# A change to a kernel

A Trainium2 kernel in Tile for eight cores. Each change is traced through the code before it is run; then its result is given, and at the end why.

## The inputs

From the reference program:

~~~python
kernel_name = 'mk_xattn_seq_d1_seqx_r4_c5e457'
~~~

The reference program's inputs, by name, type and shape, before any split over the cores:

~~~text
x: bfloat16 [4, 512, 512]
ctx_2048: bfloat16 [4, 64, 512]
mask_Bx1xSxS2_ff0: bfloat16 [4, 1, 512, 64]
L0_xattn_Wq: bfloat16 [512, 512]
L0_xattn_bq: bfloat16 [512]
L0_xattn_Wk: bfloat16 [512, 128]
L0_xattn_bk: bfloat16 [128]
L0_xattn_Wv: bfloat16 [512, 128]
L0_xattn_bv: bfloat16 [128]
L0_xattn_Wo: bfloat16 [512, 512]
L0_xattn_bo: bfloat16 [512]
L0_xattn_gamma: bfloat16 [512]
L0_xattn_beta: bfloat16 [512]
~~~

## The kernel

This version passes the check below.

~~~python
from concourse import bass, mybir
from concourse.libnrt import ArmIdentity, get_dma_mask_from_physical
BF16 = mybir.dt.bfloat16
F32 = mybir.dt.float32
ALU = mybir.AluOpType
ACT = mybir.ActivationFunctionType
AX = mybir.AxisListType
ET = mybir.EngineType
N_ARMS = 256
P = 128
H = 512
NK = 4
NC = 4
S = 64
R = 2
HD = 16
G = 4
EPS = 1e-6
PW = 34
ORDER = """
bkbq warm cT@0 bvdma sel kid0 warm2 xT0@1 cTe xTe0 xT1@0 kid1 gm kn@2 xTe1 kne cTd mT@3 mTe bq@1 bqe
kps@4 kse0 kse1 Q0_0@2 qo0_0_0 qo0_0_1 va kd0_0 kd1_0 Q1_0@1 qo1_0_1 kd0_1 kd1_1 Q0_1@4 row0_0 kd0_2
kd1_2 V@2 row1_0 ve0 qo0_1_0 S1@3 qo1_0_0 K1@0 row1_1 qo0_1_1 S0@5 row0_1 mx1 Q1_1@6 nb1 qo1_1_1
S5@1 qo1_1_0 S2@3 S3@4 S4@7 mx0 ve1 mx2 N1 K0@2 nb0 mx3 N0 S7@3 K2@6 nb2 N2 ex1 PV1@4 ex0 PV0@4 nw1
mx4 nb3 K3@7 N3 K4@2 mx7 nb4 N4 ex2 ex3 xb0 nr1 mx5 nb7 ex4 K7@4 N7 ex7 PV2@7 PV3@7 nr3 S6@1 nx1
K5@6 nb5 AT0_01@2 ae0_01 PV4@3 nx3 N5 YI0@7 PV7@4 mx6 nr7 AT0_23@2 Y0_01 ex5 xb1 nx7 PV5@3 nr5
ae0_23 nb6 nw5 nx5 Y0_23 bn0 K6@2 N6 ex6 ag0 ln0 YI1@3 AT1_3@6 tt0 AT1_01@6 PV6@4 ae1_01 ae1_3 Y1_01
nr6 nx6 AT1_2@6 Y1_3 le0 out0 ae1_2 Y1_2 bn1 ag1 ln1 le1 tt1 out1
"""
def input_shard_spec():
    ab = ("core_a", "core_b")
    return {
        "x": (ab, "hbm", None),
        "ctx_2048": (ab, None, None),
        "mask_Bx1xSxS2_ff0": (ab, None, "hbm", None),
    }
def _rank0_of(arm):
    base = int(arm) - int(arm) % 8
    for k in range(base, base + 8):
        other = ArmIdentity(k, n=N_ARMS)
        if other.logical % 8 == 0:
            return other
    raise AssertionError
def _mask(src, dst):
    return get_dma_mask_from_physical(int(src) % 128, int(dst) % 128)
def _links(src, dst):
    return (src.pa.pnc // 2) ^ (dst.pa.pnc // 2)
def kernel(tc, ins, outs):
    nc = tc.nc
    out = outs[0].rearrange("b (h r p) d -> (b h) r p d", h=2, r=R, p=P)
    x = ins["x"][0].rearrange("(r p) d -> p r d", p=P)
    ctx = ins["ctx_2048"][0]
    mask = ins["mask_Bx1xSxS2_ff0"][0, 0].rearrange("(r p) s -> p r s", p=P)
    Wq = ins["L0_xattn_Wq"].rearrange("(p k) n -> p k n", k=NK)
    Wk = ins["L0_xattn_Wk"].rearrange("(p k) n -> p k n", k=NK)
    Wv = ins["L0_xattn_Wv"].rearrange("(p k) n -> p k n", k=NK)
    Wo = ins["L0_xattn_Wo"].rearrange("(k p) n -> p k n", k=NK)
    PE, DVE, ACTE, POOL, SP = ET.PE, ET.DVE, ET.Activation, ET.Pool, ET.SP
    lo, hi = slice(0, S), slice(S, P)
    with (
        tc.sbuf_pool(name="sb", bufs=1) as sb,
        tc.psum_pool(name="ps", bufs=1) as ps,
    ):
        def tile(name, shape, dtype=BF16):
            return sb.tile([P] + list(shape), dtype, name=name)
        ctx_sb = sb.tile([S, H], BF16, name="ctx_sb")
        x_sb = tile("x_sb", [R, H])
        m_sb = tile("m_sb", [R, S])
        wk_sb = tile("wk_sb", [NK, P])
        wv_sb = tile("wv_sb", [NK, P])
        wq_sb = [tile(f"wq{i}", [NK, 256]) for i in range(2)]
        wo_sb = tile("wo_sb", [NK, H])
        brow = tile("brow", [H + 2 * P])
        bo_b = tile("bo_b", [H])
        xb = tile("xb", [R, H])
        gam = tile("gam", [H])
        bet = tile("bet", [H])
        ident = tile("ident", [P])
        ones = tile("ones", [P])
        zero = tile("zero", [P])
        gm = tile("gm", [G], F32)
        gmi = tile("gmi", [P], F32)
        gmb = tile("gmb", [G, S])
        eps = tile("eps", [1], F32)
        sel = tile("sel", [8, G, HD])
        bk_r = brow[:, 0:P]
        bq_r = brow[:, P:P + H]
        bv_r = brow[:, P + H:2 * P + H]
        QM = [tile(f"QM{i}", [NC, R, P]) for i in range(2)]
        KM = [tile(f"KM{i}", [NC, G, S]) for i in range(2)]
        VA = tile("VA", [8, PW])
        cT = tile("cT", [NK, 2, S])
        kn = tile("kn", [S])
        k_sb = tile("k_sb", [NC, S])
        mT = tile("mT", [R, P])
        xT = tile("xT", [NK, R, P])
        bq = tile("bq", [NC], F32)
        y_sb = [tile(f"y{r}", [H]) for r in range(R)]
        an = [tile(f"an{r}", [H]) for r in range(R)]
        aT = [tile(f"aT{r}", [NK, P]) for r in range(R)]
        rec = [tile(f"rec{r}", [NC, 8], F32) for r in range(R)]
        gath = [tile(f"gath{r}", [7, H]) for r in range(R)]
        def row(name):
            return ins[name][:].unsqueeze(0)
        turn = {}
        def bank(name, b, dtype=F32, n=512):
            turn[name] = ps.tile([P, n], dtype, tag=f"b{b}", bufs=1, name=name)
            return turn[name]
        def mm(*args, **kw):
            nc.tensor.matmul(*args, **kw)
        def warm(n):
            for _ in range(n):
                mm(turn["wu"][:], zero[:], zero[:, 0:1].to_broadcast([P, 512]), start=True, stop=True)
        def c_transpose(b):
            t = bank("cT", b, BF16, 1024)
            for k in range(NK):
                nc.tensor.transpose(t[:, k * S:(k + 1) * S], ctx_sb[:, k::NK], ident[0:S, 0:S])
        def c_out():
            nc.vector.tensor_copy(cT[:, :, 0, :], turn["cT"][:, 0:NK * S].rearrange("p (k s) -> p k s", k=NK))
        def c_twice():
            nc.gpsimd.tensor_copy(cT[:, :, 1, :], cT[:, :, 0, :])
        def x_transpose(b, r):
            t = bank(f"xT{r}", b, BF16, 1024)
            for k in range(NK):
                nc.tensor.transpose(t[:, k * P:(k + 1) * P], x_sb[:, r, k::NK], ident[:])
        def x_out(r):
            nc.scalar.copy(xT[:, :, r, :], turn[f"xT{r}"][:, 0:H].rearrange("p (k n) -> p k n", k=NK))
        def kn_mm(b):
            o = bank("kn", b)[:, 0:S]
            for k in range(NK):
                mm(o, wk_sb[:, k, :], cT[:, k, 0, :], start=(k == 0), stop=False)
            mm(o, bk_r, ones[:, 0:S], start=False, stop=True)
        def kn_out():
            nc.vector.tensor_copy(kn[:], turn["kn"][:, 0:S])
        def k_mm(b):
            o = bank("kps", b)
            for c in range(NC):
                mm(
                    o[:, c * S:(c + 1) * S], sel[:, 2 * c:2 * c + 2].rearrange("p a g d -> p (a g d)"), kn[:],
                    start=True, stop=True,
                )
        def k_out(c0, c1):
            nc.vector.tensor_copy(
                k_sb[:, c0:c1].rearrange("p c s -> p (c s)"), turn["kps"][:, c0 * S:c1 * S])
        def k_ident(i):
            h = (hi, lo)[i]
            nc.vector.tensor_copy(
                KM[i][h].rearrange("p c g s -> p (c g) s"), ident[h, h].unsqueeze(1).to_broadcast([S, NC * G, S]))
        def k_diag(i, c0, n):
            h = (lo, hi)[i]
            nc.vector.tensor_tensor(
                KM[i][h, c0:c0 + n], k_sb[h, c0:c0 + n].unsqueeze(2).to_broadcast([S, n, G, S]),
                gmb[h].unsqueeze(1).to_broadcast([S, n, G, S]), op=ALU.mult,
            )
        def group_mask():
            nc.vector.tensor_copy(gmi[:], ident[:])
            nc.vector.tensor_reduce(
                gm[:], gmi[:].rearrange("p (h g d) -> p g h d", h=2, g=G), axis=AX.XY, op=ALU.max,
            )
            nc.vector.tensor_scalar(
                gmb[:], gm[:].unsqueeze(2).to_broadcast([P, G, S]), 0.25, None, op0=ALU.mult,
            )
        def m_transpose(b):
            t = bank("mT", b, BF16, 1024)
            for r in range(R):
                for h in (lo, hi):
                    nc.tensor.transpose(t[h, r * P:(r + 1) * P], m_sb[:, r], ident[:])
        def m_out():
            nc.scalar.copy(mT[:].rearrange("p r n -> p (r n)"), turn["mT"][:, 0:R * P])
        def mask_rows(eng, i, r):
            h = (hi, lo)[i]
            eng.tensor_copy(QM[i][h, :, r, :], mT[h, r].unsqueeze(1).to_broadcast([S, NC, P]))
        def bq_mm(b):
            o = bank("bq", b)
            for c in range(NC):
                mm(o[:, c:c + 1], bq_r[:, c * P:(c + 1) * P], ones[:, 0:1], start=True, stop=True)
        def bq_out():
            nc.scalar.copy(bq[:], turn["bq"][:, 0:NC])
        def q_mm(b, r, p):
            t = bank(f"q{r}_{p}", b)
            for c in (2 * p, 2 * p + 1):
                o = t[:, (c % 2) * P:(c % 2 + 1) * P]
                for k in range(NK):
                    mm(
                        o, wq_sb[p][:, k, (c % 2) * P:(c % 2 + 1) * P], xT[:, k, r, :],
                        start=(k == 0), stop=(r == 1 and k == NK - 1),
                    )
                if r == 0:
                    mm(o, bq_r[:, c * P:(c + 1) * P], ones[:], start=False, stop=True)
        def q_out(r, p, i):
            h = (lo, hi)[i]
            t = turn[f"q{r}_{p}"]
            if r == 0:
                nc.scalar.copy(QM[i][h, 2 * p:2 * p + 2, 0, :], t[h, 0:2 * P].rearrange("p (c n) -> p c n", c=2))
            else:
                for c in (2 * p, 2 * p + 1):
                    nc.scalar.activation(
                        QM[i][h, c, 1, :], t[h, (c % 2) * P:(c % 2 + 1) * P], ACT.Identity, bias=bq[h, c:c + 1])
        def v_mm(b):
            o = bank("v", b)[:, 0:P]
            for k in range(NK):
                mm(o, cT[:, k].rearrange("p a s -> p (a s)"), wv_sb[:, k, :], start=(k == 0), stop=False)
            mm(o, ones[:], bv_r, start=False, stop=True)
        def v_out(i):
            h = (lo, hi)[i]
            nc.vector.tensor_copy(
                VA[h, :, i * HD:(i + 1) * HD], turn["v"][h, 0:P].rearrange("p (k d) -> p k d", d=HD))
        nm, nmb, pT = {}, {}, {}
        def s_mm(b, n):
            r, c = divmod(n, NC)
            t = bank(f"s{n}", b)
            for i in range(2):
                mm(
                    t[:, i * 256:(i + 1) * 256], QM[i][:, c, r, :],
                    KM[i][:, c].rearrange("p g s -> p (g s)"), start=True, stop=True,
                )
        def s_max(n):
            nm[n] = sb.tile([P, 8], BF16, name=f"nm{n}")
            nc.vector.tensor_reduce(
                nm[n][:], turn[f"s{n}"][:].rearrange("p (h s) -> p h s", s=S), axis=AX.X, op=ALU.max, negate=True)
        def spread(n):
            nmb[n] = sb.tile([P, 8, S], BF16, name=f"nmb{n}")
            nc.gpsimd.tensor_copy(nmb[n][:], nm[n][:].unsqueeze(2).to_broadcast([P, 8, S]))
        def t_qk(b, n):
            r, c = divmod(n, NC)
            t = bank(f"t{n}", b)
            for j in range(4):
                i, pr = j // 2, j % 2
                mm(
                    t[:, j * P:(j + 1) * P],
                    KM[i][:, c, 2 * pr:2 * pr + 2].rearrange("p g s -> p (g s)"), QM[i][:, c, r, :],
                    start=(j == 0), stop=False,
                )
        def t_max(n):
            for j in range(4):
                mm(
                    turn[f"t{n}"][:, j * P:(j + 1) * P], nmb[n][:, 2 * j:2 * j + 2].rearrange("p h s -> p (h s)"),
                    ident[:], start=False, stop=(j == 3),
                )
        def t_exp(n):
            pT[n] = sb.tile([P, 4, P], BF16, name=f"pT{n}")
            nc.scalar.activation(pT[n][:].rearrange("p j n -> p (j n)"), turn[f"t{n}"][:], ACT.Exp)
        def pv_mm(b, n):
            r, c = divmod(n, NC)
            name = f"pv{n // 2}"
            if name not in turn:
                bank(name, b)
            for j in range(4):
                at = ((c % 2) * 4 + j) * PW
                mm(turn[name][:, at:at + PW], pT[n][:, j, :], VA[:, 2 * c + j // 2, :], start=True, stop=True)
        def heads(n, w):
            r, c = divmod(n, NC)
            c0 = c + 1 - w
            at = (c0 % 2) * 4 * PW
            v = turn[f"pv{n // 2}"][:, at:at + 4 * w * PW].rearrange("p (j w) -> p j w", w=PW)
            rc = rec[r][:, c0:c0 + w].rearrange("p c h -> p (c h)").rearrange("p (j h) -> p j h", h=2)
            o = an[r][:, c0 * P:(c0 + w) * P].rearrange("p (j h d) -> p j h d", j=4 * w, h=2)
            return v[:, :, 0:32].rearrange("p j (h d) -> p j h d", h=2), v[:, :, 32:34], rc, o
        wide = {}
        def inverse(n, w):
            _, sums, rc, _ = heads(n, w)
            nc.vector.reciprocal(rc, sums)
        def pv_out(n):
            wide[n] = sb.tile([P, 8, 2, HD], F32, name=f"w{n}")
            nc.scalar.copy(wide[n][:], heads(n, 2)[0])
        def norm(n, w):
            v, _, rc, o = heads(n, w)
            eng = nc.vector
            if n in wide:
                v, eng = wide[n][:], nc.gpsimd
            eng.tensor_tensor(o, v, rc.unsqueeze(3).to_broadcast([P, 4 * w, 2, HD]), op=ALU.mult)
        def x_bias(r):
            nc.vector.tensor_tensor(xb[:, r], x_sb[:, r], bo_b[:], op=ALU.add)
        def y_init(b, r):
            mm(bank(f"y{r}", b)[:], ident[:], xb[:, r, :], start=True, stop=False)
        def a_transpose(b, r, ks):
            name = f"a{r}"
            if name not in turn:
                bank(name, b, BF16, 1024)
            for k in ks:
                nc.tensor.transpose(turn[name][:, k * P:(k + 1) * P], an[r][:, k * P:(k + 1) * P], ident[:])
        def a_out(eng, r, ks):
            k0, k1 = ks[0], ks[-1] + 1
            eng(aT[r][:, k0:k1].rearrange("p k n -> p (k n)"), turn[f"a{r}"][:, k0 * P:k1 * P])
        left = {r: NK for r in range(R)}
        def y_mm(r, ks):
            for k in ks:
                left[r] -= 1
                mm(turn[f"y{r}"][:], aT[r][:, k, :], wo_sb[:, k, :], start=False, stop=(left[r] == 0))
        st = [sb.tile([P, 6], F32, name=f"st{r}") for r in range(R)]
        mv = [sb.tile([P, 2], F32, name=f"mv{r}") for r in range(R)]
        rs = [sb.tile([P, 1], F32, name=f"rs{r}") for r in range(R)]
        tt = [sb.tile([P, H], F32, name=f"tt{r}") for r in range(R)]
        def ln_ln(r):
            nc.scalar.activation(rs[r][:], mv[r][:, 1:2], ACT.Ln, bias=eps[:])
        def ln_rstd(r):
            nc.scalar.activation(rs[r][:], rs[r][:], ACT.Exp, scale=-0.5)
        def ln_t(r):
            nc.vector.scalar_tensor_tensor(
                tt[r][:], turn[f"y{r}"][:], mv[r][:, 0:1], gam[:], op0=ALU.subtract, op1=ALU.mult)
        def ln_out(r):
            nc.vector.scalar_tensor_tensor(y_sb[r][:], tt[r][:], rs[r][:], bet[:], op0=ALU.mult, op1=ALU.add)
        def selector():
            nc.gpsimd.tensor_copy(
                sel[:], ident[:].rearrange("p (a d) -> p a d", d=HD).unsqueeze(2).to_broadcast([P, 8, G, HD]))
        def v_ones():
            nc.gpsimd.memset(VA[:], 0.0)
            nc.gpsimd.memset(VA[0:S, :, 32:33], 1.0)
            nc.gpsimd.memset(VA[S:P, :, 33:34], 1.0)
        def digits(t):
            return [int(d) for d in t]
        stages = {
            "bkbq": lambda: (
                nc.gpsimd.dma_start(bk_r[0:1], row("L0_xattn_bk")), nc.gpsimd.dma_start(bq_r[0:1], row("L0_xattn_bq"))),
            "bvdma": lambda: nc.gpsimd.dma_start(bv_r[0:1], row("L0_xattn_bv")),
            "sel": selector, "va": v_ones, "gm": group_mask,
            "warm": lambda: warm(4), "warm2": lambda: warm(1),
            "cT": c_transpose, "cTe": c_out, "cTd": c_twice, "kn": kn_mm, "kne": kn_out, "kps": k_mm,
            "kse0": lambda: k_out(0, 1), "kse1": lambda: k_out(1, NC), "mT": m_transpose, "mTe": m_out,
            "bq": bq_mm, "bqe": bq_out, "V": v_mm,
        }
        for r in range(R):
            stages |= {
                f"xT{r}": lambda b, r=r: x_transpose(b, r), f"xTe{r}": lambda r=r: x_out(r),
                f"xb{r}": lambda r=r: x_bias(r), f"YI{r}": lambda b, r=r: y_init(b, r),
                f"bn{r}": lambda r=r: nc.vector.bn_stats(st[r][:], turn[f"y{r}"][:]),
                f"ag{r}": lambda r=r: nc.vector.bn_aggr(mv[r][:], st[r][:]),
                f"ln{r}": lambda r=r: ln_ln(r), f"le{r}": lambda r=r: ln_rstd(r),
                f"tt{r}": lambda r=r: ln_t(r), f"out{r}": lambda r=r: ln_out(r),
            }
            for p in range(2):
                stages[f"Q{r}_{p}"] = lambda b, r=r, p=p: q_mm(b, r, p)
                for i in range(2):
                    stages[f"qo{r}_{p}_{i}"] = lambda r=r, p=p, i=i: q_out(r, p, i)
            for g in ("01", "23", "0", "1", "2", "3"):
                stages[f"AT{r}_{g}"] = lambda b, r=r, g=g: a_transpose(b, r, digits(g))
                stages[f"ae{r}_{g}"] = lambda r=r, g=g: a_out(nc.scalar.copy, r, digits(g))
                stages[f"aev{r}_{g}"] = lambda r=r, g=g: a_out(nc.vector.tensor_copy, r, digits(g))
                stages[f"Y{r}_{g}"] = lambda r=r, g=g: y_mm(r, digits(g))
        for i in range(2):
            stages |= {f"kid{i}": lambda i=i: k_ident(i), f"ve{i}": lambda i=i: v_out(i)}
            for c, n in enumerate((1, 1, 2)):
                stages[f"kd{i}_{c}"] = lambda i=i, c=c, n=n: k_diag(i, c, n)
            for r in range(R):
                stages[f"row{i}_{r}"] = lambda i=i, r=r: mask_rows(nc.gpsimd, i, r)
                stages[f"rowv{i}_{r}"] = lambda i=i, r=r: mask_rows(nc.vector, i, r)
        for n in range(R * NC):
            w = 1 if n >= R * NC - 2 else 2
            stages |= {
                f"S{n}": lambda b, n=n: s_mm(b, n), f"mx{n}": lambda n=n: s_max(n), f"nb{n}": lambda n=n: spread(n),
                f"K{n}": lambda b, n=n: t_qk(b, n), f"N{n}": lambda n=n: t_max(n), f"ex{n}": lambda n=n: t_exp(n),
                f"PV{n}": lambda b, n=n: pv_mm(b, n), f"nr{n}": lambda n=n, w=w: inverse(n, w),
                f"nw{n}": lambda n=n: pv_out(n), f"nx{n}": lambda n=n, w=w: norm(n, w),
            }
        with tc.manual_schedule():
            nc.vector.memset(brow[:, 0:P], 0.0)
            nc.sync.dma_start(ctx_sb[:], ctx)
            nc.sync.dma_start(x_sb[:], x)
            nc.sync.dma_start(wk_sb[:], Wk)
            nc.sync.dma_start(m_sb[:], mask)
            nc.sync.dma_start(wq_sb[0][:], Wq[:, :, 0:256])
            nc.sync.dma_start(wq_sb[1][:], Wq[:, :, 256:512])
            nc.sync.dma_start(wv_sb[:], Wv)
            nc.sync.dma_start(bo_b[:], ins["L0_xattn_bo"][:].partition_broadcast(P))
            nc.sync.dma_start(wo_sb[:], Wo)
            nc.sync.dma_start(gam[:], ins["L0_xattn_gamma"][:].partition_broadcast(P))
            nc.sync.dma_start(bet[:], ins["L0_xattn_beta"][:].partition_broadcast(P))
            nc.scalar.preload_act_table_set("natural_log_exp_and_others")
            nc.vector.memset(zero[:], 0.0)
            nc.vector.memset(brow[:, P:], 0.0)
            nc.vector.memset(ones[:], 1.0)
            nc.vector.memset(eps[:], EPS)
            nc.gpsimd.memset(ident[:], 1.0)
            nc.gpsimd.affine_select(
                out=ident[:], in_=ident[:], pattern=[[-1, P]], compare_op=ALU.is_equal,
                fill=0.0, base=0, channel_multiplier=1,
            )
            bank("wu", 7)
            for step in ORDER.split():
                name, _, b = step.partition("@")
                stages[name](*([int(b)] if b else []))
        with tc.collective(
            replica_groups=[list(range(8))], shared_outs=[g[:] for g in gath], sems=7 * R,
        ) as cc:
            for arm in tc.SwitchCoreId([POOL, SP], n=N_ARMS):
                rank = arm.logical % 8
                root = _rank0_of(arm)
                if rank:
                    for r in range(R):
                        cc.remote_dma(
                            gath[r][:, rank - 1, :], y_sb[r][:], remote_sem=cc.sems[r * 7 + rank - 1],
                            pid=root.pa.pnc, routing_id=root.pa.rid, dma_engine_mask=_mask(arm, root),
                        )
                else:
                    base = int(arm) - int(arm) % 8
                    others = [ArmIdentity(k, n=N_ARMS) for k in range(base, base + 8) if k != int(root)]
                    lanes = {o.logical % 8: bin(_mask(o, root)).count("1") for o in others}
                    turns = {d: sorted(o.logical % 8 for o in others if _links(o, root) == d) for d in (0, 3, 1, 2)}
                    writes = [[o] for d in (0, 3) for o in turns[d]] + [turns[1], turns[2]]
                    cc.wait_entry_barrier(synchronizes=[g[:] for g in gath])
                    for r in range(R):
                        nc.sync.dma_start(out[0, r], y_sb[r][:])
                        for w in writes:
                            for o in w:
                                cc.wait_inc(
                                    cc.sems[r * 7 + o - 1], lanes[o], acquire=[gath[r][:, o - 1, :]])
                            a, z = w[0], w[-1]
                            at = slice(a - 1, z, max(z - a, 1))
                            nc.sync.dma_start(
                                out[a:z + 1:max(z - a, 1), r].rearrange("b p d -> p b d"), gath[r][:, at, :])
~~~

## The check

Each version is built for the chip and then run in the instruction-level simulator with its race detector on. The run must end, and the outputs must be finite and agree with the reference within bounds. A version can fail by a data race, a semaphore race, a deadlock, NaN or inf, wrong values, a read of memory that it has not written, or a refusal by the build. The simulator fills memory that was never written with NaN and refuses most reads of bytes that still belong to an earlier tile. Tile gives a tile its slot at its first write; tiles of one tag take their slots in the order in which the code first writes them, while other ready work may be reordered; a deadlock over slots is found when the kernel is built.

## Change 1, to the kernel above

~~~diff
--- before.py
+++ after.py
@@ -18,14 +18,14 @@
 EPS = 1e-6
 PW = 34
 ORDER = """
-bkbq warm cT@0 bvdma sel kid0 warm2 xT0@1 cTe xTe0 xT1@0 kid1 gm kn@2 xTe1 kne cTd mT@3 mTe bq@1 bqe
-kps@4 kse0 kse1 Q0_0@2 qo0_0_0 qo0_0_1 va kd0_0 kd1_0 Q1_0@1 qo1_0_1 kd0_1 kd1_1 Q0_1@4 row0_0 kd0_2
-kd1_2 V@2 row1_0 ve0 qo0_1_0 S1@3 qo1_0_0 K1@0 row1_1 qo0_1_1 S0@5 row0_1 mx1 Q1_1@6 nb1 qo1_1_1
-S5@1 qo1_1_0 S2@3 S3@4 S4@7 mx0 ve1 mx2 N1 K0@2 nb0 mx3 N0 S7@3 K2@6 nb2 N2 ex1 PV1@4 ex0 PV0@4 nw1
-mx4 nb3 K3@7 N3 K4@2 mx7 nb4 N4 ex2 ex3 xb0 nr1 mx5 nb7 ex4 K7@4 N7 ex7 PV2@7 PV3@7 nr3 S6@1 nx1
-K5@6 nb5 AT0_01@2 ae0_01 PV4@3 nx3 N5 YI0@7 PV7@4 mx6 nr7 AT0_23@2 Y0_01 ex5 xb1 nx7 PV5@3 nr5
-ae0_23 nb6 nw5 nx5 Y0_23 bn0 K6@2 N6 ex6 ag0 ln0 YI1@3 AT1_3@6 tt0 AT1_01@6 PV6@4 ae1_01 ae1_3 Y1_01
-nr6 nx6 AT1_2@6 Y1_3 le0 out0 ae1_2 Y1_2 bn1 ag1 ln1 le1 tt1 out1
+kid0 kid1 bkbq warm cT@0 xT0@1 cTe gm xT1@2 kn@0 mT@3 bvdma sel bq@4 kne va xTe0 xTe1 cTd mTe row1_0
+kps@2 kse1 bqe row0_0 kse0 Q0_0@0 qo0_0_0 kd1_1 kd0_0 kd0_2 kd0_1 Q0_1@4 V@2 kd1_0 ve1 qo0_0_1
+Q1_0@3 S1@0 qo0_1_0 qo0_1_1 S0@4 qo1_0_0 Q1_1@1 kd1_2 row0_1 S3@5 mx1 row1_1 nb1 mx0 ve0 qo1_0_1
+K1@6 S2@0 qo1_1_0 S5@3 S4@4 qo1_1_1 N1 K0@2 ex1 mx3 nb0 N0 mx2 nb3 S6@5 K3@1 N3 mx5 PV1@0 ex0 PV0@0
+K5@3 mx6 nb2 K2@2 N2 nr1 ex3 S7@1 xb0 nb5 N5 nw1 ex2 mx4 nb6 ex5 PV3@0 K6@5 N6 ex6 PV2@0 nx1
+AT0_01@2 mx7 ae0_01 PV5@3 K4@1 nr3 nb4 N4 nx3 ex4 nb7 YI0@5 AT0_23@2 ae0_23 Y0_01 xb1 PV4@3 nr5
+PV6@1 nw5 Y0_23 K7@2 nr6 nx6 nx5 bn0 N7 YI1@3 ex7 ag0 AT1_2@0 AT1_01@0 ln0 ae1_01 ae1_2 PV7@1 tt0
+nr7 nx7 Y1_01 le0 out0 AT1_3@0 Y1_2 ae1_3 Y1_3 bn1 ag1 ln1 le1 tt1 out1
 """
 def input_shard_spec():
     ab = ("core_a", "core_b")
@@ -314,7 +314,7 @@
                 nc.gpsimd.dma_start(bk_r[0:1], row("L0_xattn_bk")), nc.gpsimd.dma_start(bq_r[0:1], row("L0_xattn_bq"))),
             "bvdma": lambda: nc.gpsimd.dma_start(bv_r[0:1], row("L0_xattn_bv")),
             "sel": selector, "va": v_ones, "gm": group_mask,
-            "warm": lambda: warm(4), "warm2": lambda: warm(1),
+            "warm": lambda: warm(5), "warm2": lambda: warm(1),
             "cT": c_transpose, "cTe": c_out, "cTd": c_twice, "kn": kn_mm, "kne": kn_out, "kps": k_mm,
             "kse0": lambda: k_out(0, 1), "kse1": lambda: k_out(1, NC), "mT": m_transpose, "mTe": m_out,
             "bq": bq_mm, "bqe": bq_out, "V": v_mm,
@@ -354,11 +354,11 @@
             }
         with tc.manual_schedule():
             nc.vector.memset(brow[:, 0:P], 0.0)
+            nc.sync.dma_start(x_sb[:], x)
             nc.sync.dma_start(ctx_sb[:], ctx)
-            nc.sync.dma_start(x_sb[:], x)
             nc.sync.dma_start(wk_sb[:], Wk)
+            nc.sync.dma_start(wq_sb[0][:], Wq[:, :, 0:256])
             nc.sync.dma_start(m_sb[:], mask)
-            nc.sync.dma_start(wq_sb[0][:], Wq[:, :, 0:256])
             nc.sync.dma_start(wq_sb[1][:], Wq[:, :, 256:512])
             nc.sync.dma_start(wv_sb[:], Wv)
             nc.sync.dma_start(bo_b[:], ins["L0_xattn_bo"][:].partition_broadcast(P))
~~~

### Trace

**Step 1. Diff, in order.**
- ORDER hunk: a new sequence of stages and new PSUM tags `b0`..`b6` for the tiles. `warm2` is gone. No stage function changes.
- `warm(4)` becomes `warm(5)`: one more matmul into `wu` in bank 7.
- Loads on the sync queue: `x_sb` now precedes `ctx_sb`, and `wq_sb[0]` precedes `m_sb`. Shapes are unchanged.

**Step 2. Names.** Is every token of the new ORDER a key of `stages`? `kid0 kid1`, `kd{i}_{c}`, `AT1_2`, `AT1_01`, `AT1_3`, `ae1_2`, `Y1_2` and `PV0`..`PV7` come from the loops. Every stage whose lambda takes `b` carries an `@`. The old order used the same set except `warm2`, whose key remains but is not called. The names resolve.

**Step 3. Loads.** The swapped `dma_start` calls write distinct tiles, and each is traced before its first reader (`cT@0`, `xT0@1`, `mT@3`, `Q0_0@0`). `bkbq` still follows both `brow` memsets, and `bvdma` follows them and precedes `V@2`. Readers wait for the load itself, so queue position decides nothing but time.

**Step 4. Warm.** `wu` gets five matmuls with `start=True, stop=True` on one engine. No later token names bank 7, and nothing reads `wu`.

**Step 5. Front part, reads against writes.**
- `kid0 kid1` read `ident`, written by `memset` and `affine_select` before the loop.
- `cTe` precedes `kn@0`, which reads `cT[:, k, 0, :]`. `kne` and `sel` precede `kps@2`.
- `cTd` fills the second half of `cT` before `V@2` reads `cT[:, k]`.
- `mTe` precedes `row1_0` and `row0_0`. `gm` precedes every `kd`.
- `kse1` precedes `kd1_1`. `kse0` precedes `kd0_0` and `kd1_0`.
- `va` precedes `ve1` and `ve0`, so the zero memset cannot wipe the V values.
- `bqe` precedes `qo1_0_0`, the first use of the `bq` bias tile.

**Step 6. First scores.** Could `S1@0` read an unfilled part of QM or KM? n=1 gives r=0, c=1. QM[0] low comes from `qo0_0_0`, QM[0] high from `row0_0`, QM[1] high from `qo0_0_1`, and QM[1] low from `row1_0`. KM[0] column 1 comes from `kid0` and `kd0_1`, KM[1] from `kid1` and `kd1_1`. All ten tokens stand earlier. S0 adds `kd0_0`, `kd1_0`. S3 (c=3) needs `qo0_1_0`, `qo0_1_1`, `kd0_2`, `kd1_2`; the last two cover columns 2..3 and stand before it. S5 and S4 need `row0_1`, `row1_1`, `qo1_0_0`, `qo1_0_1`: present. S6 and S7 need `qo1_1_0`, `qo1_1_1`: present.

**Step 7. Banks.** With `bufs=1`, the next tile of a tag must be written only after the last access to the earlier one. An old access placed later on the writing engine would make an in-order deadlock.
- b0: cT (`cTe`) → kn (`kne`) → q0_0 (`qo0_0_0`, `qo0_0_1`) → s1 (`mx1`) → s2 (`mx2`) → pv0 (`nr1`, `nw1`) → pv1 (`nr3`, `nx3`) → a1. Each closer precedes the following writer, `PV3@0` coming after `nw1`, and `AT1_2@0` after `nx3`.
- b1: xT0 (`xTe0`) → q1_1 (`qo1_1_1`) → t3 (`ex3`) → s7 (`mx7`) → t4 (`ex4`) → pv3.
- b2: xT1 (`xTe1`) → kps (`kse1`, `kse0`) → v (`ve1`, `ve0`) → t0 (`ex0`) → t2 (`ex2`) → a0 (`ae0_01`, `ae0_23`) → t7.
- b3: mT (`mTe`) → q1_0 (`qo1_0_0`, `qo1_0_1`) → s5 (`mx5`) → t5 (`ex5`) → pv2 (`nr5`, `nw5`) → y1.
- b4: bq (`bqe`) → q0_1 (`qo0_1_0`, `qo0_1_1`) → s0 (`mx0`) → s4.
- b5: s3 (`mx3`) → s6 (`mx6`) → t6 (`ex6`) → y0. b6: t1 only.

All edges point backward in the trace, so no cycle forms.

**Step 8. A slice of a replaced tile.** `nx1` follows `PV3@0`, yet `heads(1, 2)` still slices `turn["pv0"]`, whose bank now holds pv1. Does an instruction read it? In `norm`, `if n in wide` replaces `v` by `wide[n][:]`, and `sums` is discarded. The issued operands are `wide[1]`, `rec[0]` and `an[0]`, all SBUF and legal for GpSimd. The name lookup uses key `pv0`, not the bank. Only a Python view is made. Whether the builder objects to a view alone is not printed.

**Step 9. Softmax chain.** For each n, mx → nb → N, with K before N and N before ex:
- n=1: `mx1 nb1 K1 N1 ex1`; n=0: `mx0 K0 nb0 N0 ex0`; n=3: `mx3 nb3 K3 N3 ex3`.
- n=2: `mx2 nb2 K2 N2 ex2`; n=5: `mx5 K5 nb5 N5 ex5`; n=6: `mx6 nb6 K6 N6 ex6`.
- n=4: `mx4 K4 nb4 N4 ex4`; n=7: `mx7 nb7 K7 N7 ex7`.

`start=(j == 0)` clears the bank once, and the other three column blocks overwrite where bits are clear. Then N adds. Nothing else writes that bank between K and N.

**Step 10. PV and norms.** `PV1 ex0 PV0` precedes `nr1` (w=2, columns 0 and 1). PV3 and PV2 precede `nr3`. PV5 and PV4 precede `nr5`. For n=6, w=1: c0=2 and offset 0, so only PV6 is needed before `nr6 nx6`. PV7 then writes offset 136 in the same bank with `start=True`. By the Trainium skill's PSUM page, `first_mm` clears bits and not data, and no group there accumulates across stages. The DVE reads `nr6`, `nx6` against PE's PV7 share a bank. Both are accesses of tile pv3, which Tile serializes per bank within a tensor.

**Step 11. Tail.** `nx1` fills `an[0]` 0:256 before `AT0_01`, and `nx3` fills 256:512 before `AT0_23`. `nx6` fills `an[1]` 256:384 before `AT1_2`, `nx5` fills 0:256 before `AT1_01`, and `nx7` fills 384:512 before `AT1_3`. Each `ae` precedes its `Y`. `xb0` precedes `YI0`, and `xb1` precedes `YI1`. `left[1]` runs 4→2→1→0, so stop falls on `Y1_3`; `left[0]` runs 4→2→0. `bn`, `ag`, `ln`, `le`, `tt`, `out` keep their dependencies; `tt0` before `le0` needs only `mv` and `gam`.

**Step 12. Weighing.** No read precedes its write, no bank is taken early, and the values are computed by the same operations. The riskiest new access is `nx1` after pv0's bank changes hands, closed by `v, eng = wide[n][:], nc.gpsimd`. Next is PV7 against `nx6`, closed by tracking within one tile. The forecast is a pass.

Verdict before the run: it passes the check (chance of passing: 92 in 100).

### Result

The version passed the check.

## Why change 1 passed

A near version deadlocked:

~~~text
concourse.bass_interp.DeadlockException: Deadlock detected!
Tile t2_338 (needed by I-339, InstMatmult from kernel.py::110) is waiting for a slot of tag 'b7' of pool 'ps' (bufs=1); all of that tag's slots are held by wu_171.
If the tiles on a line above must be live at the same time, raise bufs= for their tag or give some of them another tag.
Core 0, ins I-340, InstMatmult from kernel.py::110 deadlocked waiting for instruction I-339, InstMatmult from kernel.py::110 to start in instruction I-340
Core 0, ins I-341, InstMatmult from kernel.py::110 deadlocked waiting for instruction I-339, InstMatmult from kernel.py::110 to start in instruction I-341
[cut]
~~~

From that version to this one:

~~~diff
--- before.py
+++ after.py
@@ -19,12 +19,12 @@
 PW = 34
 ORDER = """
-kid0 kid1 bkbq bvdma warm sel cT@0 xT1@1 xT0@2 cTe kn@0 gm xTe1 mT@3 cTd kne va bq@1 kps@0 kse1 kse0
-xTe0 Q0_0@2 kd1_1 kd1_0 mTe row0_0 kd0_1 Q0_1@3 qo0_0_0 kd0_2 kd0_0 row1_0 qo0_0_1 qo0_1_0 V@0 ve1
-Q1_1@4 S1@2 qo0_1_1 row1_1 bqe kd1_2 Q1_0@1 S0@3 row0_1 qo1_1_1 qo1_0_1 mx1 K1@5 ve0 nb1 mx0 nb0
-S2@6 mx2 S3@2 nb2 K0@0 mx3 xb0 K2@7 qo1_1_0 K7@4 qo1_0_0 N1 S7@6 mx7 nb3 ex1 S4@1 S6@3 mx4 N0 ex0
-K3@5 nb7 mx6 N3 ex3 N2 K4@6 S5@1 mx5 ex2 nb4 PV0@0 PV1@0 nw1 N7 ex7 PV3@3 nb6 PV2@3 nr3 nr1 N4 nb5
-ex4 K6@7 N6 nx3 PV7@0 K5@4 AT0_23@6 nr7 N5 nx7 ex6 ae0_23 YI0@3 ex5 PV6@0 nx1 xb1 AT0_01@6 nr6 PV4@7
-Y0_23 PV5@7 nx6 nr5 ae0_01 Y0_01 nw5 AT1_3@0 AT1_2@0 bn0 ae1_2 nx5 YI1@6 Y1_2 ae1_3 ag0 ln0 tt0
-AT1_01@0 ae1_01 le0 Y1_3 out0 warm2 Y1_01 bn1 ag1 tt1 ln1 le1 out1
+kid0 kid1 bkbq warm cT@0 xT0@1 cTe gm xT1@2 kn@0 mT@3 bvdma sel bq@4 kne va xTe0 xTe1 cTd mTe row1_0
+kps@2 kse1 bqe row0_0 kse0 Q0_0@0 qo0_0_0 kd1_1 kd0_0 kd0_2 kd0_1 Q0_1@4 V@2 kd1_0 ve1 qo0_0_1
+Q1_0@3 S1@0 qo0_1_0 qo0_1_1 S0@4 qo1_0_0 Q1_1@1 kd1_2 row0_1 S3@5 mx1 row1_1 nb1 mx0 ve0 qo1_0_1
+K1@6 S2@0 qo1_1_0 S5@3 S4@4 qo1_1_1 N1 K0@2 ex1 mx3 nb0 N0 mx2 nb3 S6@5 K3@1 N3 mx5 PV1@0 ex0 PV0@0
+K5@3 mx6 nb2 K2@2 N2 nr1 ex3 S7@1 xb0 nb5 N5 nw1 ex2 mx4 nb6 ex5 PV3@0 K6@5 N6 ex6 PV2@0 nx1
+AT0_01@2 mx7 ae0_01 PV5@3 K4@1 nr3 nb4 N4 nx3 ex4 nb7 YI0@5 AT0_23@2 ae0_23 Y0_01 xb1 PV4@3 nr5
+PV6@1 nw5 Y0_23 K7@2 nr6 nx6 nx5 bn0 N7 YI1@3 ex7 ag0 AT1_2@0 AT1_01@0 ln0 ae1_01 ae1_2 PV7@1 tt0
+nr7 nx7 Y1_01 le0 out0 AT1_3@0 Y1_2 ae1_3 Y1_3 bn1 ag1 ln1 le1 tt1 out1
 """
 def input_shard_spec():
@@ -315,5 +315,5 @@
             "bvdma": lambda: nc.gpsimd.dma_start(bv_r[0:1], row("L0_xattn_bv")),
             "sel": selector, "va": v_ones, "gm": group_mask,
-            "warm": lambda: warm(6), "warm2": lambda: warm(1),
+            "warm": lambda: warm(5), "warm2": lambda: warm(1),
             "cT": c_transpose, "cTe": c_out, "cTd": c_twice, "kn": kn_mm, "kne": kn_out, "kps": k_mm,
             "kse0": lambda: k_out(0, 1), "kse1": lambda: k_out(1, NC), "mT": m_transpose, "mTe": m_out,
~~~

The easiest break was tag `b7`, whose single slot (`bufs=1`) is taken by `wu` in the warm matmuls. A tag's slot goes to the next tile only after the last access to the one holding it. That rule is Tile's, and the message shows it at work.

The near version placed `K2@7` early and `warm2` almost last, after `out0`. `warm2` writes `turn["wu"]`, so `wu` was still live when `t2` needed the slot. Under `manual_schedule` the tensor matmuls keep their traced order, so the late `warm2` sits behind the matmuls that wait. The message says this: `t2_338` waits for tag `b7`, "held by wu_171", and I-340 and I-341 wait for I-339.

This version has no `warm2` in `ORDER` and no `@7` token, so `wu` is the only tile of `b7` and `warm` its only user. Changing `warm(6)` to `warm(5)` has no part in it. The kernel before the change did use bank 7 later, but its `warm2` stood before `S4@7`.

In the other banks each tile's last read precedes the next tile's first write, for example `nw1` before `PV3@0`, `ex4` before `PV6@1` and `ae0_23` before `K7@2`.

On a chip. No chip run of this version is shown, and a pass in the simulator leaves that open.

The trace in hindsight. Step 4 decided it for `b7`: "No later token names bank 7" recounts true. Step 7 decided it for the other tags; its chains recount correctly.

Step 6 is false in "All ten tokens stand earlier": it names eight, and all eight do precede `S1@0`.

Step 12 is false in "The riskiest new access is `nx1`". In the kernel before the change, `K7@4` already took the bank of `pv0` ahead of `nx1`.

Step 11 is incomplete where it says that `tt0` "needs only `mv` and `gam`": `ln_t` also reads `turn["y0"]`, which `Y0_23` completes earlier, so the order still holds.

Step 8 left open whether the builder objects to a view of a replaced tile; the pass settles that it does not.

To carry over. When a manual stage order is rewritten, list for every single-slot PSUM tag the last use of each tile, warm-up tiles included, and check that it precedes the first write of the next tile of that tag.
